# A change to a kernel

A Trainium2 kernel in Tile. Each change is traced through the code before it is run; then its result is given, and at the end why.

## The inputs

The reference program's inputs, by name, type and shape:

~~~text
x: float32 [64, 128, 128]
ctx_768: float32 [64, 77, 96]
L0_xattn_w_q: float32 [128, 1024]
L0_xattn_w_kv: float32 [96, 2048]
L0_xattn_w_out: float32 [1024, 128]
L0_xattn_b_out: float32 [128]
L0_ffn_router_w: float32 [8, 128]
L0_ffn_w1: float32 [8, 176, 128]
L0_ffn_w2: float32 [8, 128, 176]
L0_ffn_w3: float32 [8, 176, 128]
L0_ffn_sw1: float32 [176, 128]
L0_ffn_sw2: float32 [128, 176]
L0_ffn_sw3: float32 [176, 128]
~~~

## The kernel

This version passes the check below.

~~~python
from contextlib import ExitStack
import concourse.bass as bass
import concourse.tile as tile
from concourse import mybir
from concourse._compat import with_exitstack
from concourse.masks import make_identity
F32 = mybir.dt.float32
AF = mybir.ActivationFunctionType
ALU = mybir.AluOpType
AX = mybir.AxisListType
B, NQ, D = 64, 128, 128
NKV, DC = 77, 96
NH, HD = 16, 64
INNER = NH * HD
NCHUNK = INNER // 128
E, I = 8, 176
IR = I - 128
HI = 64 + IR
NPAIR = E // 2
G = 4
NG = B // G
T = G * NQ
TK = G * NKV
EPS = 1e-5
AHEAD = 2
LEAST = 2.0**-126
SCALE = HD ** -0.5
@with_exitstack
def xattn_moe_kernel(
    ctx: ExitStack,
    tc: tile.TileContext,
    x: bass.AP,
    ctxT: bass.AP,
    w_q: bass.AP,
    w_kv: bass.AP,
    w_out: bass.AP,
    b_out: bass.AP,
    rwT: bass.AP,
    w13: bass.AP,
    w2f: bass.AP,
    w2r: bass.AP,
    sw13: bass.AP,
    sw2: bass.AP,
    out: bass.AP,
):
    nc = tc.nc
    PSUM = bass.MemoryType.PSUM
    const = ctx.enter_context(tc.tile_pool(name="const", bufs=1))
    grp = ctx.enter_context(tc.tile_pool(name="grp", bufs=2))
    bat = ctx.enter_context(tc.tile_pool(name="bat", bufs=2))
    ffn = ctx.enter_context(tc.tile_pool(name="ffn", bufs=2))
    small = ctx.enter_context(tc.tile_pool(name="small", bufs=3))
    ps_s = ctx.enter_context(tc.tile_pool(name="ps_s", bufs=2, space=PSUM))
    ps_g = ctx.enter_context(tc.tile_pool(name="ps_g", bufs=4, space=PSUM))
    ident = const.tile([128, 128], F32, name="ident")
    make_identity(nc, ident)
    mhalf = const.tile([128, G], F32, name="mhalf")
    nc.gpsimd.memset(mhalf, -0.5)
    rank = const.tile([128, G, E], F32, name="rank")
    for e in range(E):
        nc.gpsimd.memset(rank[:, :, e : e + 1], float(E - e))
    wq_sb = const.tile([D, INNER], F32, name="wq_sb")
    wkv_sb = const.tile([DC, 2 * INNER], F32, name="wkv_sb")
    wo_sb = const.tile([128, NCHUNK, D], F32, name="wo_sb")
    bo_sb = const.tile([128, D], F32, name="bo_sb")
    rw_sb = const.tile([D, E], F32, name="rw_sb")
    w13_sb = const.tile([D, NPAIR, 6, 128], F32, name="w13_sb")
    w2f_sb = const.tile([128, E, D], F32, name="w2f_sb")
    w2r_sb = const.tile([HI, NPAIR, 2 * D], F32, name="w2r_sb")
    sw13_sb = const.tile([D, 2 * I], F32, name="sw13_sb")
    sw2f_sb = const.tile([128, D], F32, name="sw2f_sb")
    sw2r_sb = const.tile([IR, D], F32, name="sw2r_sb")
    def load_inputs(g):
        xg = grp.tile([128, G, D], F32, tag="xg", name=f"xg_{g}", bufs=3)
        nc.sync.dma_start(out=xg, in_=x[g * G : (g + 1) * G].rearrange("b t d -> t b d"))
        cT = grp.tile([DC, TK], F32, tag="cT", name=f"cT_{g}", bufs=3)
        nc.sync.dma_start(out=cT, in_=ctxT[:, g * TK : (g + 1) * TK])
        return xg, cT
    first = load_inputs(0)
    nc.scalar.dma_start(out=wq_sb, in_=w_q)
    nc.gpsimd.dma_start(out=wkv_sb[:, :INNER], in_=w_kv[:, :INNER])
    nc.gpsimd.dma_start(out=wkv_sb[:, INNER:], in_=w_kv[:, INNER:])
    nc.scalar.dma_start(out=wo_sb, in_=w_out.rearrange("(c p) d -> p c d", p=128))
    nc.scalar.dma_start(out=bo_sb, in_=b_out.rearrange("(o d) -> o d", o=1).broadcast_to([128, D]))
    nc.gpsimd.dma_start(out=rw_sb, in_=rwT)
    nc.gpsimd.dma_start(out=w13_sb, in_=w13)
    nc.gpsimd.dma_start(out=w2f_sb, in_=w2f)
    nc.gpsimd.dma_start(out=w2r_sb, in_=w2r)
    nc.gpsimd.dma_start(out=sw13_sb, in_=sw13)
    nc.gpsimd.dma_start(out=sw2f_sb, in_=sw2[:128])
    nc.gpsimd.dma_start(out=sw2r_sb, in_=sw2[128:])
    def bank(name, p=128):
        return ps_g.tile([128, 512], F32, tag="g", name=name)[:p]
    def layernorm_T(src, tag, name):
        st = small.tile([128, G, 6], F32, tag="st", name=f"st_{name}")
        mv = small.tile([128, G, 2], F32, tag="mv", name=f"mv_{name}")
        for b in range(G):
            nc.vector.bn_stats(st[:, b, :], src[:, b, :])
        for b in range(G):
            nc.vector.bn_aggr(mv[:, b, :], st[:, b, :])
        ve = small.tile([128, G], F32, tag="ve", name=f"ve_{name}")
        nc.vector.tensor_scalar(ve, mv[:, :, 1], EPS, None, ALU.add)
        rs = small.tile([128, G], F32, tag="rs", name=f"rs_{name}")
        nc.gpsimd.tensor_tensor(rs, ve, mhalf, ALU.pow)
        xn = grp.tile([128, G, D], F32, tag="xn", name=f"xn_{name}")
        for b in range(G):
            nc.vector.tensor_scalar(
                xn[:, b, :], src[:, b, :], mv[:, b, 0:1], rs[:, b : b + 1], ALU.subtract, ALU.mult
            )
        pt = bank(f"pxT_{name}")
        for b in range(G):
            nc.tensor.transpose(pt[:, b * 128 : (b + 1) * 128], xn[:, b, :], ident)
        xT = grp.tile([D, T], F32, tag=tag, name=f"{tag}_{name}")
        nc.scalar.copy(xT, pt)
        return xT
    def project(g, xg, cT):
        xb = grp.tile([128, G, D], F32, tag="xb", name=f"xb_{g}")
        nc.gpsimd.tensor_tensor(
            xb, xg, bo_sb.rearrange("p (o d) -> p o d", o=1).broadcast_to([128, G, D]), ALU.add
        )
        xnT = layernorm_T(xg, "xnT", f"a{g}")
        qT = grp.tile([128, NCHUNK, T], F32, tag="qT", name=f"qT_{g}")
        kT = grp.tile([128, NCHUNK, TK], F32, tag="kT", name=f"kT_{g}")
        for c in range(NCHUNK):
            cs = slice(c * 128, (c + 1) * 128)
            pq = bank(f"pq_{g}_{c}")
            nc.tensor.matmul(pq, wq_sb[:, cs], xnT, start=True, stop=True)
            nc.scalar.copy(qT[:, c, :], pq)
            pk = bank(f"pk_{g}_{c}")
            nc.tensor.matmul(pk[:, :TK], wkv_sb[:, cs], cT, start=True, stop=True)
            nc.vector.tensor_copy(kT[:, c, :], pk[:, :TK])
        return xb, qT, kT
    def over_keys(a):
        return a.rearrange("p r (j o) -> p r j o", o=1).broadcast_to([128, 2, 4, NKV])
    def attention(g, cT, xb, qT, kT):
        x1 = grp.tile([128, G, D], F32, tag="x1", name=f"x1_{g}")
        held = {}
        def scores(b, t):
            n = f"{g}_{b}_{t}"
            ts, ks = slice(b * NQ, (b + 1) * NQ), slice(b * NKV, (b + 1) * NKV)
            ps = ps_s.tile([128, 2, 512], F32, tag="s", name=f"ps_{n}")
            for j in range(4):
                c = 4 * t + j
                for r in range(2):
                    hs = slice(r * HD, (r + 1) * HD)
                    nc.tensor.matmul(
                        ps[:, r, j * NKV : (j + 1) * NKV], qT[hs, c, ts], kT[hs, c, ks], start=True, stop=True
                    )
            sc = ps[:, :, : 4 * NKV].rearrange("p r (j k) -> p r j k", k=NKV)
            mx = small.tile([128, 2, 4], F32, tag="mx", name=f"mx_{n}")
            nc.vector.tensor_reduce(mx, sc, AX.X, ALU.max)
            at = bat.tile([128, 2, 4, NKV], F32, tag="at", name=f"at_{n}", bufs=4)
            nc.vector.tensor_tensor(at, sc, over_keys(mx), ALU.subtract)
            nc.scalar.activation(at, at, AF.Exp, scale=SCALE)
            sm = small.tile([128, 2, 4], F32, tag="sm", name=f"sm_{n}")
            nc.vector.tensor_reduce(sm, at, AX.X, ALU.add)
            ri = small.tile([128, 2, 4], F32, tag="ri", name=f"ri_{n}")
            nc.vector.reciprocal(ri, sm)
            nc.gpsimd.tensor_tensor(at, at, over_keys(ri), ALU.mult)
            return at
        def values(b):
            v = bat.tile([NKV, INNER], F32, tag="v", name=f"v_{g}_{b}", bufs=3)
            for h in range(2):
                pv = bank(f"pv_{g}_{b}_{h}", NKV)
                nc.tensor.matmul(
                    pv,
                    cT[:, b * NKV : (b + 1) * NKV],
                    wkv_sb[:, INNER + h * 512 : INNER + (h + 1) * 512],
                    start=True,
                    stop=True,
                )
                nc.scalar.copy(v[:, h * 512 : (h + 1) * 512], pv)
            oT = bat.tile([128, NCHUNK, NQ], F32, tag="oT", name=f"oT_{g}_{b}", bufs=3)
            return v, oT
        def transposed(b, t, at):
            n = f"{g}_{b}_{t}"
            aT = bat.tile([NKV, 4, 2, NQ], F32, tag="aT", name=f"aT_{n}", bufs=3)
            for jj in range(2):
                pa = bank(f"pa_{n}_{jj}", NKV)
                for k in range(4):
                    nc.tensor.transpose(pa[:, k * NQ : (k + 1) * NQ], at[:, k % 2, 2 * jj + k // 2, :], ident)
                dst = aT[:, 2 * jj : 2 * jj + 2].rearrange("p j r q -> p (j r q)")
                if jj == 0:
                    nc.scalar.copy(dst, pa)
                else:
                    nc.vector.tensor_copy(dst, pa)
            return aT
        def weighted(b, t, aT):
            v, oT = held[b]
            po = bank(f"po_{g}_{b}_{t}")
            for j in range(4):
                for r in range(2):
                    h = 8 * t + 2 * j + r
                    nc.tensor.matmul(
                        po[r * HD : (r + 1) * HD, j * NQ : (j + 1) * NQ],
                        v[:, h * HD : (h + 1) * HD],
                        aT[:, j, r, :],
                        start=True,
                        stop=True,
                    )
            nc.scalar.copy(oT[:, 4 * t : 4 * t + 4, :].rearrange("p c q -> p (c q)"), po)
        def project_out(b):
            oT = held[b][1]
            py = bank(f"py_{g}_{b}")
            for c in range(NCHUNK):
                nc.tensor.matmul(py[:, :D], oT[:, c, :], wo_sb[:, c, :], start=(c == 0), stop=(c == NCHUNK - 1))
            nc.vector.tensor_tensor(x1[:, b, :], py[:, :D], xb[:, b, :], ALU.add)
        units = [(b, t) for b in range(G) for t in range(2)]
        at, aT = {}, {}
        for i in range(len(units) + AHEAD + 2):
            if i < len(units):
                b, t = units[i]
                at[i] = scores(b, t)
                if t == 0:
                    held[b] = values(b)
            k = i - AHEAD
            if 0 <= k < len(units):
                aT[k] = transposed(*units[k], at.pop(k))
            k -= 1
            if 0 <= k < len(units):
                weighted(*units[k], aT.pop(k))
            k -= 1
            if 0 <= k < len(units) and units[k][1] == 1:
                project_out(units[k][0])
        return x1
    def gates(g, x2T):
        shape = [128, G, E]
        def wide(a):
            return a.rearrange("p (b o) -> p b o", o=1).broadcast_to(shape)
        def t3(tag):
            return small.tile(shape, F32, tag=tag, name=f"{tag}_{g}", bufs=2)
        def t2(tag):
            return small.tile([128, G], F32, tag=tag, name=f"{tag}_{g}", bufs=2)
        pl = bank(f"pl_{g}")
        for b in range(G):
            nc.tensor.matmul(
                pl[:, b * E : (b + 1) * E], x2T[:, b * NQ : (b + 1) * NQ], rw_sb, start=True, stop=True
            )
        lg = t3("lg")
        nc.vector.tensor_copy(lg.rearrange("p b e -> p (b e)"), pl[:, : G * E])
        m = t2("gm")
        nc.vector.tensor_reduce(m, lg, AX.X, ALU.max)
        sc = t3("gsc")
        nc.vector.tensor_tensor(sc, lg, wide(m), ALU.subtract)
        nc.scalar.activation(sc, sc, AF.Exp)
        s = t2("gs")
        nc.vector.tensor_reduce(s, sc, AX.X, ALU.add)
        ri = t2("gri")
        nc.vector.reciprocal(ri, s)
        nc.vector.tensor_tensor(sc, sc, wide(ri), ALU.mult)
        nc.vector.scalar_tensor_tensor(sc, sc, LEAST, sc, ALU.is_ge, ALU.mult)
        def first_max(src, k):
            mk = t2(f"gm{k}")
            nc.vector.tensor_reduce(mk, src, AX.X, ALU.max)
            eq = t3(f"geq{k}")
            nc.vector.tensor_tensor(eq, src, wide(mk), ALU.is_equal)
            nc.vector.tensor_tensor(eq, eq, rank, ALU.mult)
            ik = t2(f"gi{k}")
            nc.vector.tensor_reduce(ik, eq, AX.X, ALU.max)
            nc.vector.tensor_tensor(eq, eq, wide(ik), ALU.is_equal)
            return eq
        one = first_max(sc, 1)
        rest = t3("grest")
        nc.vector.scalar_tensor_tensor(rest, one, -2.0, sc, ALU.mult, ALU.add)
        two = first_max(rest, 2)
        gate = t3("gate")
        nc.vector.tensor_tensor(gate, one, two, ALU.add)
        nc.vector.tensor_tensor(gate, gate, lg, ALU.mult)
        return gate
    def feed_forward(g, x1, x2T, gate):
        def hidden(p):
            shared = p == NPAIR
            hs = []
            for i in range(2 if shared else 3):
                if shared:
                    m = 128 if i == 0 else IR
                    l1 = sw13_sb[:, i * 128 : i * 128 + m]
                    l3 = sw13_sb[:, I + i * 128 : I + i * 128 + m]
                else:
                    m = 128 if i < 2 else HI
                    l1 = w13_sb[:, p, 2 * i, :m]
                    l3 = w13_sb[:, p, 2 * i + 1, :m]
                n = f"{g}_{p}_{i}"
                p1 = bank(f"p1_{n}", m)
                nc.tensor.matmul(p1, l1, x2T, start=True, stop=True)
                p3 = bank(f"p3_{n}", m)
                nc.tensor.matmul(p3, l3, x2T, start=True, stop=True)
                a = ffn.tile([128, T], F32, tag="a", name=f"a_{n}", bufs=3)[:m]
                nc.scalar.activation(a, p1, AF.Silu)
                h = ffn.tile([128, T], F32, tag=f"h{i}", name=f"h_{n}")[:m]
                nc.vector.tensor_tensor(h, a, p3, ALU.mult)
                hs.append(h)
            return hs
        def combined(p, hs):
            shared = p == NPAIR
            for b in range(G):
                ts = slice(b * NQ, (b + 1) * NQ)
                py = bank(f"pf_{g}_{p}_{b}")
                if shared:
                    nc.tensor.matmul(py[:, :D], hs[0][:, ts], sw2f_sb, start=True, stop=False)
                    nc.tensor.matmul(py[:, :D], hs[1][:, ts], sw2r_sb, start=False, stop=True)
                    nc.vector.tensor_tensor(x1[:, b, :], py[:, :D], x1[:, b, :], ALU.add)
                    continue
                nc.tensor.matmul(py[:, : 2 * D], hs[2][:, ts], w2r_sb[:, p, :], start=True, stop=False)
                for k in range(2):
                    nc.tensor.matmul(
                        py[:, k * D : (k + 1) * D], hs[k][:, ts], w2f_sb[:, 2 * p + k, :], start=False, stop=(k == 1)
                    )
                for k in range(2):
                    e = 2 * p + k
                    nc.vector.scalar_tensor_tensor(
                        x1[:, b, :], py[:, k * D : (k + 1) * D], gate[:, b, e : e + 1], x1[:, b, :], ALU.mult, ALU.add
                    )
        hs = hidden(0)
        for p in range(NPAIR + 1):
            ahead = hidden(p + 1) if p < NPAIR else None
            combined(p, hs)
            hs = ahead
        nc.sync.dma_start(out=out[g * G : (g + 1) * G].rearrange("b t d -> t b d"), in_=x1)
    cT = first[1]
    projected = project(0, *first)
    for g in range(NG):
        loaded = load_inputs(g + 1) if g + 1 < NG else None
        x1 = attention(g, cT, *projected)
        if loaded is not None:
            cT = loaded[1]
            projected = project(g + 1, *loaded)
        x2T = layernorm_T(x1, "x2T", f"f{g}")
        gate = gates(g, x2T)
        feed_forward(g, x1, x2T, gate)
def _laid_out(inputs):
    import numpy as np
    a = {k: np.asarray(v) for k, v in inputs.items()}
    f = np.float32
    w1, w3 = (a[f"L0_ffn_{n}"].transpose(2, 0, 1) for n in ("w1", "w3"))
    w13 = np.zeros((D, NPAIR, 6, 128), f)
    for k, w in enumerate((w1, w3)):
        for r in range(2):
            w13[:, :, 2 * r + k, :] = w[:, r::2, :128]
            w13[:, :, 4 + k, 64 * r : 64 * r + IR] = w[:, r::2, 128:]
    w2 = a["L0_ffn_w2"].transpose(2, 0, 1)
    w2r = np.zeros((HI, NPAIR, 2 * D), f)
    for r in range(2):
        w2r[64 * r : 64 * r + IR, :, r * D : (r + 1) * D] = w2[128:, r::2, :]
    return {
        "x": a["x"],
        "ctxT": a["ctx_768"].transpose(2, 0, 1).reshape(DC, B * NKV),
        "w_q": a["L0_xattn_w_q"],
        "w_kv": a["L0_xattn_w_kv"],
        "w_out": a["L0_xattn_w_out"],
        "b_out": a["L0_xattn_b_out"],
        "rwT": a["L0_ffn_router_w"].T,
        "w13": w13,
        "w2f": w2[:128],
        "w2r": w2r,
        "sw13": np.concatenate([a["L0_ffn_sw1"].T, a["L0_ffn_sw3"].T], axis=1),
        "sw2": a["L0_ffn_sw2"].T,
    }
def kernel(**inputs):
    import numpy as _np
    import concourse.bacc as _bacc
    import concourse.tile as _tile
    from concourse.bass_utils import run_bass_kernel_spmd as _run
    nc = _bacc.Bacc("TRN2", target_bir_lowering=False, num_devices=1)
    arrays, args = {}, []
    for name, v in _laid_out(inputs).items():
        v = _np.ascontiguousarray(v)
        arrays[f"in_{name}_dram"] = v
        args.append(nc.dram_tensor(f"in_{name}_dram", v.shape, mybir.dt.from_np(v.dtype), kind="ExternalInput").ap())
    out = nc.dram_tensor("out_0_dram", (B, NQ, D), F32, kind="ExternalOutput").ap()
    with _tile.TileContext(nc) as tc:
        xattn_moe_kernel(tc, *args, out)
    r = _run(nc, [arrays], core_ids=[0])
    return r.results[0]["out_0_dram"]
~~~

## The check

Each version is built for the chip and then run in the instruction-level simulator with its race detector on. The run must end, and the outputs must be finite and agree with the reference within bounds. A version can fail by a data race, a semaphore race, a deadlock, NaN or inf, wrong values, a read of memory that it has not written, or a refusal by the build. The simulator fills memory that was never written with NaN and refuses most reads of bytes that still belong to an earlier tile. Tile gives a tile its slot at its first write; tiles of one tag take their slots in the order in which the code first writes them, while other ready work may be reordered; a deadlock over slots is found when the kernel is built.

## Change 1, to the kernel above

~~~diff
--- before.py
+++ after.py
@@ -31,8 +31,9 @@
     tc: tile.TileContext,
     x: bass.AP,
     ctxT: bass.AP,
-    w_q: bass.AP,
-    w_kv: bass.AP,
+    wqT: bass.AP,
+    wkT: bass.AP,
+    w_v: bass.AP,
     w_out: bass.AP,
     b_out: bass.AP,
     rwT: bass.AP,
@@ -59,8 +60,10 @@
     rank = const.tile([128, G, E], F32, name="rank")
     for e in range(E):
         nc.gpsimd.memset(rank[:, :, e : e + 1], float(E - e))
-    wq_sb = const.tile([D, INNER], F32, name="wq_sb")
-    wkv_sb = const.tile([DC, 2 * INNER], F32, name="wkv_sb")
+    wqT_sb = const.tile([128, NCHUNK, D], F32, name="wqT_sb")
+    wkT_sb = const.tile([128, NCHUNK, DC], F32, name="wkT_sb")
+    wkq_sb = const.tile([DC, NH, D], F32, name="wkq_sb")
+    wv_sb = const.tile([DC, INNER], F32, name="wv_sb")
     wo_sb = const.tile([128, NCHUNK, D], F32, name="wo_sb")
     bo_sb = const.tile([128, D], F32, name="bo_sb")
     rw_sb = const.tile([D, E], F32, name="rw_sb")
@@ -77,9 +80,9 @@
         nc.sync.dma_start(out=cT, in_=ctxT[:, g * TK : (g + 1) * TK])
         return xg, cT
     first = load_inputs(0)
-    nc.scalar.dma_start(out=wq_sb, in_=w_q)
-    nc.gpsimd.dma_start(out=wkv_sb[:, :INNER], in_=w_kv[:, :INNER])
-    nc.gpsimd.dma_start(out=wkv_sb[:, INNER:], in_=w_kv[:, INNER:])
+    nc.scalar.dma_start(out=wqT_sb, in_=wqT.rearrange("(c p) d -> p c d", p=128))
+    nc.gpsimd.dma_start(out=wkT_sb, in_=wkT.rearrange("(c p) d -> p c d", p=128))
+    nc.gpsimd.dma_start(out=wv_sb, in_=w_v)
     nc.scalar.dma_start(out=wo_sb, in_=w_out.rearrange("(c p) d -> p c d", p=128))
     nc.scalar.dma_start(out=bo_sb, in_=b_out.rearrange("(o d) -> o d", o=1).broadcast_to([128, D]))
     nc.gpsimd.dma_start(out=rw_sb, in_=rwT)
@@ -113,39 +116,55 @@
         xT = grp.tile([D, T], F32, tag=tag, name=f"{tag}_{name}")
         nc.scalar.copy(xT, pt)
         return xT
+    def fold_weights():
+        for q in range(NH // 4):
+            pw = bank(f"pw_{q}", DC)
+            for k in range(4):
+                h = 4 * q + k
+                hs = slice((h % 2) * HD, (h % 2 + 1) * HD)
+                nc.tensor.matmul(
+                    pw[:, k * D : (k + 1) * D], wkT_sb[hs, h // 2, :], wqT_sb[hs, h // 2, :], start=True, stop=True
+                )
+            dst = wkq_sb[:, 4 * q : 4 * q + 4, :].rearrange("p h d -> p (h d)")
+            if q % 2 == 0:
+                nc.scalar.copy(dst, pw)
+            else:
+                nc.vector.tensor_copy(dst, pw)
     def project(g, xg, cT):
         xb = grp.tile([128, G, D], F32, tag="xb", name=f"xb_{g}")
         nc.gpsimd.tensor_tensor(
             xb, xg, bo_sb.rearrange("p (o d) -> p o d", o=1).broadcast_to([128, G, D]), ALU.add
         )
-        xnT = layernorm_T(xg, "xnT", f"a{g}")
-        qT = grp.tile([128, NCHUNK, T], F32, tag="qT", name=f"qT_{g}")
-        kT = grp.tile([128, NCHUNK, TK], F32, tag="kT", name=f"kT_{g}")
-        for c in range(NCHUNK):
-            cs = slice(c * 128, (c + 1) * 128)
-            pq = bank(f"pq_{g}_{c}")
-            nc.tensor.matmul(pq, wq_sb[:, cs], xnT, start=True, stop=True)
-            nc.scalar.copy(qT[:, c, :], pq)
-            pk = bank(f"pk_{g}_{c}")
-            nc.tensor.matmul(pk[:, :TK], wkv_sb[:, cs], cT, start=True, stop=True)
-            nc.vector.tensor_copy(kT[:, c, :], pk[:, :TK])
-        return xb, qT, kT
+        kx = grp.tile([D, NH, TK], F32, tag="kx", name=f"kx_{g}")
+        xnT = None
+        for h in range(NH):
+            pk = bank(f"pk_{g}_{h}")
+            nc.tensor.matmul(pk[:, :TK], wkq_sb[:, h, :], cT, start=True, stop=True)
+            if h % 2 == 0:
+                nc.scalar.copy(kx[:, h, :], pk[:, :TK])
+            else:
+                nc.vector.tensor_copy(kx[:, h, :], pk[:, :TK])
+            if h == 7:
+                xnT = layernorm_T(xg, "xnT", f"a{g}")
+        return xb, xnT, kx
     def over_keys(a):
         return a.rearrange("p r (j o) -> p r j o", o=1).broadcast_to([128, 2, 4, NKV])
-    def attention(g, cT, xb, qT, kT):
+    def attention(g, cT, xb, xnT, kx):
         x1 = grp.tile([128, G, D], F32, tag="x1", name=f"x1_{g}")
         held = {}
         def scores(b, t):
             n = f"{g}_{b}_{t}"
             ts, ks = slice(b * NQ, (b + 1) * NQ), slice(b * NKV, (b + 1) * NKV)
             ps = ps_s.tile([128, 2, 512], F32, tag="s", name=f"ps_{n}")
-            for j in range(4):
-                c = 4 * t + j
-                for r in range(2):
-                    hs = slice(r * HD, (r + 1) * HD)
-                    nc.tensor.matmul(
-                        ps[:, r, j * NKV : (j + 1) * NKV], qT[hs, c, ts], kT[hs, c, ks], start=True, stop=True
-                    )
+            for r in range(2):
+                h = 8 * t + 4 * r
+                nc.tensor.matmul(
+                    ps[:, r, : 4 * NKV].rearrange("p (j k) -> p j k", k=NKV),
+                    xnT[:, ts],
+                    kx[:, h : h + 4, ks],
+                    start=True,
+                    stop=True,
+                )
             sc = ps[:, :, : 4 * NKV].rearrange("p r (j k) -> p r j k", k=NKV)
             mx = small.tile([128, 2, 4], F32, tag="mx", name=f"mx_{n}")
             nc.vector.tensor_reduce(mx, sc, AX.X, ALU.max)
@@ -165,7 +184,7 @@
                 nc.tensor.matmul(
                     pv,
                     cT[:, b * NKV : (b + 1) * NKV],
-                    wkv_sb[:, INNER + h * 512 : INNER + (h + 1) * 512],
+                    wv_sb[:, h * 512 : (h + 1) * 512],
                     start=True,
                     stop=True,
                 )
@@ -174,13 +193,13 @@
             return v, oT
         def transposed(b, t, at):
             n = f"{g}_{b}_{t}"
-            aT = bat.tile([NKV, 4, 2, NQ], F32, tag="aT", name=f"aT_{n}", bufs=3)
-            for jj in range(2):
-                pa = bank(f"pa_{n}_{jj}", NKV)
-                for k in range(4):
-                    nc.tensor.transpose(pa[:, k * NQ : (k + 1) * NQ], at[:, k % 2, 2 * jj + k // 2, :], ident)
-                dst = aT[:, 2 * jj : 2 * jj + 2].rearrange("p j r q -> p (j r q)")
-                if jj == 0:
+            aT = bat.tile([NKV, 8, NQ], F32, tag="aT", name=f"aT_{n}", bufs=3)
+            for r in range(2):
+                pa = bank(f"pa_{n}_{r}", NKV)
+                for j in range(4):
+                    nc.tensor.transpose(pa[:, j * NQ : (j + 1) * NQ], at[:, r, j, :], ident)
+                dst = aT[:, 4 * r : 4 * r + 4].rearrange("p h q -> p (h q)")
+                if r == 0:
                     nc.scalar.copy(dst, pa)
                 else:
                     nc.vector.tensor_copy(dst, pa)
@@ -194,7 +213,7 @@
                     nc.tensor.matmul(
                         po[r * HD : (r + 1) * HD, j * NQ : (j + 1) * NQ],
                         v[:, h * HD : (h + 1) * HD],
-                        aT[:, j, r, :],
+                        aT[:, 2 * j + r, :],
                         start=True,
                         stop=True,
                     )
@@ -317,6 +336,7 @@
             combined(p, hs)
             hs = ahead
         nc.sync.dma_start(out=out[g * G : (g + 1) * G].rearrange("b t d -> t b d"), in_=x1)
+    fold_weights()
     cT = first[1]
     projected = project(0, *first)
     for g in range(NG):
@@ -345,8 +365,9 @@
     return {
         "x": a["x"],
         "ctxT": a["ctx_768"].transpose(2, 0, 1).reshape(DC, B * NKV),
-        "w_q": a["L0_xattn_w_q"],
-        "w_kv": a["L0_xattn_w_kv"],
+        "wqT": a["L0_xattn_w_q"].T,
+        "wkT": a["L0_xattn_w_kv"][:, :INNER].T,
+        "w_v": a["L0_xattn_w_kv"][:, INNER:],
         "w_out": a["L0_xattn_w_out"],
         "b_out": a["L0_xattn_b_out"],
         "rwT": a["L0_ffn_router_w"].T,
~~~

### Trace

1. The diff, hunk by hunk.
 - Signature: `w_q` and `w_kv` become `wqT`, `wkT`, `w_v`.
 - Const tiles: `wq_sb` and `wkv_sb` go. `wqT_sb` [128,8,128], `wkT_sb` [128,8,96], `wkq_sb` [96,16,128] and `wv_sb` [96,1024] come.
 - Loads: three DMAs fill the new weight tiles.
 - `fold_weights`: 16 matmuls into four `bank` tiles (tag "g"), copied to `wkq_sb`.
 - `project`: `qT`, `kT` go. `kx` [128,16,308] comes, with 16 matmuls, and the layernorm moves to `h == 7`.
 - `scores`: eight matmuls with K=64 become two with K=128 and N=308.
 - `values`: reads `wv_sb`.
 - `transposed`, `weighted`: `aT` is indexed by head within the unit.
 - Main body calls `fold_weights()`. The host layout supplies the transposes.

2. Space. Const: 4096+8192 = 12288 bytes leave, and 4096+3072+8192+4096 = 19456 arrive, so +7168. Group pool: `qT` 2×16384 and `kT` 2×9856 leave (52480), and `kx` 2×19712 = 39424 arrives, so −13056. The net is −5888 bytes. PSUM is unchanged: `ps_s` 2×2 banks and `ps_g` 4 banks, 8 in all. Closed.

3. Loads. `wkT` is `w_kv[:, :INNER].T`, [1024,96]; with `"(c p) d -> p c d"`, head h lies in chunk h//2 at partitions 64·(h%2) to 64·(h%2)+63. The same holds for `wqT`. For h=0: partitions 0–63, chunk 0; h=5: 64–127, chunk 2; h=15: 64–127, chunk 7. `wv_sb[:, h*512:(h+1)*512]` is the old column `INNER + h*512`. Each DMA covers its whole tile, so no unwritten bytes are read.

4. Algebra of the fold. `lhsT = wkT_sb[hs, h // 2, :]` is [64,96] and `rhs = wqT_sb[hs, h // 2, :]` is [64,128]; the result [96,128] is Wk_h·Wq_hᵀ, indexed by context and model channel. Then `wkq_sb[:, h, :]` as lhsT against `cT` [96,308] gives [128,308], and `xnT[:, ts]` as lhsT against `kx` gives xn·Wq_h·Wk_hᵀ·cᵀ. This is the old score, and `SCALE` stays in the Exp. The values are right if the fold lands correctly.

5. PSUM writes of the fold. In trip q=0, `pw` is one 2 KiB bank, partitions 0–95. The matmuls are:
 - k=0, h=0: `hs` = 0:64, columns 0–127.
 - k=1, h=1: `hs` = 64:128, columns 128–255.
 - k=2, h=2: `hs` = 0:64, columns 256–383.
 - k=3, h=3: `hs` = 64:128, columns 384–511.
 The operands' start partition picks the row position, so these alternate between array rows 0–63 and 64–127, with all outputs in quadrants 0–2 of one bank. Trips q=1 to 3 repeat the pattern.

6. Can k=0 and k=1 be in flight together? They use disjoint row groups. The Trainium skill's TensorE page has matmuls at different row positions running concurrently, starting about 4 ns apart. In-order start and finish therefore does not keep their write streams apart. No wait lies between them: both are TensorE instructions with disjoint output columns, no copy intervenes, and the only consumer is the copy after k=3.

7. Do disjoint columns rescue it? The Trainium skill's PSUM page says that different row tiles may not access the same bank at the same time, that software must synchronize them, and that two TensorE writes from different row tiles of one tiling mode into one bank × quadrant raise the collision error. It measures error 1004 at 4 or more fp32 columns per matmul; here there are 128. Disjoint columns are no protection. Tile gives two TensorE instructions queue order only, and across row tiles that is not enough. The suspicion stands.

8. Contrast with the old scores: those also had K=64 halves, but wrote `ps[:, r, ...]`, where each `r` is its own 2 KiB bank, so rows 0–63 always wrote bank 0 of the pair and rows 64–127 bank 1. `fold_weights` has no such split: `pw[:, k * D : (k + 1) * D]` puts both in one bank.

9. has_written in the fold: each matmul has `start=True`. Clearing the bank's bits changes no data, and none accumulates over another. No fault from the flags.

10. `project`. `wkq_sb` is written whole by the four copies: q=0 heads 0–3, q=3 heads 12–15. The call precedes `project(0, *first)`, and Tile tracks the read. Each `pk` writes 308 columns, and only `:TK` is read. At h=7, `layernorm_T` takes one bank between `pk_7` and `pk_8`; every earlier bank has its copy already coded. No slot cycle arises. K=96 starts at row 0 every time, so these do not form disjoint row tiles.

11. `scores`. rhs `kx[:, h : h + 4, ks]` is [128,4,77] and the output is 308 fp32 = 1232 bytes, within one bank. For t=1, r=1: h=12, heads 12–15. All of `sc` is written before the reduce. Full-array K=128 leaves no row-tile pair.

12. Head order. `at[:, r, j]` is head 8t+4r+j, and `aT[:, 4r+j]` receives it. `weighted` takes h=8t+2j+r with `aT[:, 2j+r]`: for t=0, j=3, r=1, head 7 against index 7, which is r=1, j=3 in the transpose. It matches. The `po` outputs at partitions 0 and 64 differ by column tile over the same K=77 rows, and different column tiles may share a bank.

13. Lifetimes. `xnT` and `kx` have two slots each. Attention on g is coded wholly before project g+1, and slot reuse at g+2 waits for attention g's matmuls, already coded. No cycle.

14. Weighing. Arithmetic, space, head order and lifetimes hold. The one fault is in `fold_weights`: neighbouring matmuls from row tiles 0 and 64 write one bank and the same quadrants with nothing ordering them. It occurs at the kernel's start on all four trips, before any output. The fold has right values in a serial run, so the forecast is a race report of the PSUM bank-conflict kind rather than wrong values.

Verdict before the run: it fails with a data race (chance of passing: 8 in 100).

### Result

The version failed with a data race.

~~~text
PsumBankConflict: PSUM bank conflict (core 0): PE WRITE(pw_0_121) and the earlier PE WRITE(pw_0_121) both use PSUM bank 4, partitions 0-31, and nothing orders them: the earlier instruction is PE instruction #1 and engine PE is only synchronized with PE instructions through #0. PSUM collision: two Tensor Engine matmuls from different row tiles (stationary operands at SBUF partitions 0 and 64, tiling mode 64x128) write the same PSUM bank quadrant (partitions 0-95 and 0-95) without ordering. The PE array runs different row tiles of one tiling mode concurrently; on trn2 this is NRT error 1004 (PSUM_COLLISION) at 4 or more fp32 columns per matmul and silently wrong sums at 1-2 columns.
Prior Instruction I-122 :  PE Matmult wait:S[DMASW0_49]>=16 out=[dt.float32@pw_0_121_set:[[512, 96], [1, 128]]] in=[dt.float32@wqT_sb_92_set:[[1024, 64], [1, 128]], dt.float32@wkT_sb_93_set:[[768, 64], [1, 96]]] start_tensor_calc=True stop_tensor_calc=True tile_size=(64, 128) tile_position=(0, 0) 
Current Instruction I-123 :  PE Matmult out=[dt.float32@pw_0_121_set+128:[[512, 96], [1, 128]]] in=[dt.float32@wqT_sb_92_set+65536:[[1024, 64], [1, 128]], dt.float32@wkT_sb_93_set+49152:[[768, 64], [1, 96]]] start_tensor_calc=True stop_tensor_calc=True tile_size=(64, 128) tile_position=(64, 0) 
~~~

## Trying a fix

Steps 5 to 7 found this fault: PE instruction #1, unordered behind #0, is the k=1 matmul of `pw_0`, from partition 64; #0 is k=0, from partition 0. Both write bank 4, partitions 0-95. Each `pw` needs heads of one parity only.

~~~diff
--- before.py
+++ after.py
@@ -121,5 +121,5 @@
             pw = bank(f"pw_{q}", DC)
             for k in range(4):
-                h = 4 * q + k
+                h = 2 * (4 * (q % 2) + k) + q // 2
                 hs = slice((h % 2) * HD, (h % 2 + 1) * HD)
                 nc.tensor.matmul(
@@ -140,5 +140,5 @@
         for h in range(NH):
             pk = bank(f"pk_{g}_{h}")
-            nc.tensor.matmul(pk[:, :TK], wkq_sb[:, h, :], cT, start=True, stop=True)
+            nc.tensor.matmul(pk[:, :TK], wkq_sb[:, (h % 2) * NCHUNK + h // 2, :], cT, start=True, stop=True)
             if h % 2 == 0:
                 nc.scalar.copy(kx[:, h, :], pk[:, :TK])
~~~

Trips 0 and 1 now take the even heads from partition 0, trips 2 and 3 the odd heads from partition 64, so no `pw` mixes row tiles, and later users of a slot wait for its copy. Head h lies in slot 8·(h%2) + h//2, which `project` reads: head 15 is slot 15, head 5 slot 10. Space is unchanged. The remaining risk is a hidden fault in the untested scores, or rounding that flips a router choice. Chance of passing: 88 in 100.

The patched version passed the check.

The pass confirms that the patched order avoids the conflict in the simulator; the patched version was not run on a chip. The cause swaps the message's numbers: "the earlier instruction is PE instruction #1", so #1 is the k=0 matmul. The patch cures the fault and keeps the fold, giving up the overlap of row tiles except between trips 1 and 2. Two banks open at once, one per parity, would also do.

## Why change 1 failed

The deciding rule stands on the Trainium skill's PSUM and TensorE pages: different row tiles run concurrently and, in one tiling mode, must not write one bank and quadrant without ordering. Tile leaves two TensorE instructions only queue order. Before the change, `ps[:, r, ...]` gave each half its own bank. A chip would be harmed too: the PSUM page measured error 1004 at 4 or more fp32 columns, and here there are 128 per matmul.

The trace in hindsight. The forecast was right, and steps 5 to 7 decided it. The run confirms the first pair, k=0 and k=1 of q=0. The same pattern on the later three trips follows from the code; the run stopped before them. Step 8 correctly names the separate banks of the old `scores`. Recounted, the space figures (+7168, −13056, net −5888 bytes) hold, and so does the head mapping of step 12.

The patched version changes which heads the copies of step 10 fill and the slot that `project` reads, and leaves the code of steps 11 to 13 as it was. Its pass settles those doubts for the simulator. No second fault showed.

To carry over. When matmuls with K of 64 or less are packed into one PSUM bank and quadrant, check the start partition of each stationary operand: neighbours at different row tiles of one tiling mode need separate banks or quadrants, a shared start partition, or an ordering between them, even when their output columns are disjoint.
